# A change to a kernel

A Trainium2 kernel in raw Bass. Each change is traced through the code before it is run; then its result is given, and at the end why.

## The inputs

From the reference program:

~~~python
kernel_name = 'mk_prb_d1_jaxref_r4_43d43f'
_drawn_inputs = setup_inputs
def setup_inputs(seed: int=0):
    np.random.seed(seed)
    _w = jnp.asarray
    def _L0_attn_setup():
        import jax, jax.numpy as jnp
        import numpy as np
        DIM = 256
        B, S = (4, 1024)
        key = jax.random.key(seed)
        ks = jax.random.split(key, 7)
        s = 1.0 / np.sqrt(DIM)
        return {'x': jax.random.normal(ks[0], (B, S, DIM), dtype=jnp.float32), 'wq': jax.random.uniform(ks[1], (DIM, DIM), minval=-s, maxval=s, dtype=jnp.float32), 'bq': jax.random.uniform(ks[2], (DIM,), minval=-s, maxval=s, dtype=jnp.float32), 'wk': jax.random.uniform(ks[3], (DIM, DIM), minval=-s, maxval=s, dtype=jnp.float32), 'bk': jax.random.uniform(ks[4], (DIM,), minval=-s, maxval=s, dtype=jnp.float32), 'wv': jax.random.uniform(ks[5], (DIM, DIM), minval=-s, maxval=s, dtype=jnp.float32), 'bv': jax.random.uniform(ks[6], (DIM,), minval=-s, maxval=s, dtype=jnp.float32)}
    _L0_attn_in = _L0_attn_setup()
    def _L0_ffn_setup():
        import jax, jax.numpy as jnp
        import numpy as np
        ALPHA = 1.0
        key = jax.random.key(seed)
        ks = jax.random.split(key, 7)
        B, S, IN, OUT = (8, 2048, 256, 256)
        RANK, DDIM, UDIM = (4, 100, 50)
        return {'hidden_states': jax.random.normal(ks[0], (B, S, IN), dtype=jnp.float32), 'W': jax.random.normal(ks[1], (OUT, IN), dtype=jnp.float32) * 0.02, 'b': jax.random.normal(ks[2], (OUT,), dtype=jnp.float32) * 0.02, 'lora_down': jax.random.normal(ks[3], (RANK, DDIM), dtype=jnp.float32) * 0.1, 'lora_up': jax.random.normal(ks[4], (UDIM, RANK), dtype=jnp.float32) * 0.1, 'down_aux': jax.random.normal(ks[5], (DDIM, IN), dtype=jnp.float32) * 0.03, 'up_aux': jax.random.normal(ks[6], (OUT, UDIM), dtype=jnp.float32) * 0.03}
    _L0_ffn_in = _L0_ffn_setup()
    _d = {'L0_attn_x': _L0_attn_in['x'], 'L0_attn_wq': _L0_attn_in['wq'], 'L0_attn_bq': _L0_attn_in['bq'], 'L0_attn_wk': _L0_attn_in['wk'], 'L0_attn_bk': _L0_attn_in['bk'], 'L0_attn_wv': _L0_attn_in['wv'], 'L0_attn_bv': _L0_attn_in['bv'], 'L0_ffn_W': _L0_ffn_in['W'], 'L0_ffn_b': _L0_ffn_in['b'], 'L0_ffn_lora_down': _L0_ffn_in['lora_down'], 'L0_ffn_lora_up': _L0_ffn_in['lora_up'], 'L0_ffn_down_aux': _L0_ffn_in['down_aux'], 'L0_ffn_up_aux': _L0_ffn_in['up_aux']}
    _x0 = _d['L0_attn_x']
    _d['L0_attn_x'] = jax.random.normal(jax.random.fold_in(jax.random.key(seed), 1), (8, 1024, 256), dtype=_x0.dtype)
    del _x0
    return _d
def setup_inputs(seed=0):
    import zlib
    import numpy as np
    out = dict(_drawn_inputs(seed))
    spreads = {}
    factors = {'L0_attn_wq': 4.408,
     'L0_attn_bq': 8.0,
     'L0_attn_wk': 4.331,
     'L0_attn_bk': 64.0,
     'L0_ffn_b': 2.923,
     'L0_ffn_lora_down': 2.965,
     'L0_ffn_lora_up': 3.319,
     'L0_ffn_down_aux': 3.093,
     'L0_ffn_up_aux': 3.071,
     'L0_attn_bv': 3.235}
    for name, (base, spread) in spreads.items():
        noise = np.random.default_rng([zlib.crc32(name.encode()), seed]).standard_normal(out[name].shape)
        drawn = base * np.exp(spread * noise) if base else spread * noise
        out[name] = jnp.asarray(drawn.astype(out[name].dtype))
    for name, factor in factors.items():
        out[name] = (out[name] * factor).astype(out[name].dtype)
    return out
~~~

## The kernel

This version passes the check below. Parts that the changes do not touch are left out, as marked.

~~~python
import concourse.bass as bass
from concourse import mybir
from contextlib import ExitStack
def attention_plus_lora_ffn(
    nc: bass.Bass,
    x: bass.AP,
    x_t_in: bass.AP,
    wq: bass.AP,
    bq: bass.AP,
    wk: bass.AP,
    bk: bass.AP,
    wv_t: bass.AP,
# ... lines 13 to 20 left out
):
# ... lines 22 to 25 left out
    AXIS = mybir.AxisListType.X
    B, S, D = x.shape
    PT = 128
    BANK = 512
    TILES = S // PT
    DT = D // PT
    Q = BANK
    QT = Q // PT
    CHUNKS = S // Q
    RAW = 2
    HELD = TILES - RAW
    ORDER = (4, 5, 6, 7, 2, 3, 0, 1)
    PAIRS = TILES // 2
    ONES = 2
    BLOCK = 32
    QUADS = PT // BLOCK
# ... lines 42 to 45 left out
    DMA = 16
    HALVES = [(h, d) for h in range(2) for d in range(DT)]
    NT = len(HALVES)
    NG = 2 * NT + TILES
    EARLY = 2
# ... lines 51 to 60 left out
    with ctx:
# ... lines 62 to 80 left out
        e_row = sb("e_row", [PT, D])[:, :]
# ... lines 82 to 88 left out
        stat_rows = prod[:, :, :].rearrange("p (s n) d -> p s (n d)", s=2)
        base = [sb(f"base{i}", [PT, TILES, D]) for i in range(2)]
# ... lines 91 to 95 left out
        stat_cols = sb("stat_cols", [PT, 2, TILES, QUADS])
        shift_rstd = [sb(f"shift_rstd{i}", [PT, TILES]) for i in range(2)]
        e_sum = sb("e_sum", [PT, TILES])
        e_row_sum = sb("e_row_sum", [PT, 1])
# ... lines 100 to 107 left out
        v_hi = [sb(f"v_hi{i}", [PT, TILES, D + ONES], f32r) for i in range(2)]
        v_lo = [sb(f"v_lo{i}", [PT, TILES, D], f32r) for i in range(2)]
# ... lines 110 to 116 left out
        p_hi_sb = sb("p_hi", [PT, TILES, Q], f32r)
        p_lo_sb = sb("p_lo", [PT, TILES, Q], f32r)
        p_sum_inv = sb("p_sum_inv", [PT, 2])
# ... lines 120 to 128 left out
        s_ps = [bank(f"s_ps{i}") for i in range(4)]
        o_ps = [bank(f"o_ps{i}") for i in range(2)]
        g_ps = [bank(f"g_ps{i}") for i in range(2)]
        x0_loaded = [sem(f"x0_loaded{j}") for j in range(4)]
        x_loaded = [sem(f"x_loaded{i}") for i in range(2)]
# ... lines 134 to 140 left out
        stored = [sem(f"stored{c}") for c in range(CHUNKS)]
        last_stored = [sem(f"last_stored{i}") for i in range(QT)]
# ... lines 143 to 179 left out
        e_row_sum_made = sem("e_row_sum_made")
# ... lines 181 to 185 left out
        stat_rows_made = sem("stat_rows_made")
# ... lines 187 to 193 left out
        group_done = sem("group_done")
# ... lines 195 to 204 left out
        shifted = sem("shifted")
        p_made = sem("p_made")
        p_hi_made = sem("p_hi_made")
        p_lo_made = sem("p_lo_made")
        last_p_hi_made = sem("last_p_hi_made")
        last_p_lo_made = sem("last_p_lo_made")
        pv_mm = sem("pv_mm")
        inv_made = sem("inv_made")
        out_made = sem("out_made")
        def wait(eng, semaphore, count):
            if count > 0:
                eng.wait_ge(semaphore, count)
        def half(h):
            return slice(h * (S // 2), (h + 1) * (S // 2))
        def two(ap):
            return ap.rearrange("p (t n) -> p t n", t=DT)
        def group_bank(b, k):
            if b == 0 and k < NT:
                return (g_ps + s_ps[0:2])[k]
            if b == 0 and k < 2 * NT:
                return (g_ps + s_ps[2:4])[k - NT]
            if b == 0:
                return o_ps[k % 2]
            return g_ps[k % 2]
        def rstd_count(b, half):
            return b + 2 if b else half + 1
        DVE_XN = tuple(range(3, TILES))
        def xn_count(b, tiles):
            if b == 0:
                return sum(t not in DVE_XN for t in range(tiles))
            return TILES * b + tiles - len(DVE_XN)
# ... lines 236 to 241 stand in the diff
            places = (xt_hi, xt_lo) if parts is p_hi_sb else (v_lo, v_hi)
            flat = places[j // 2][B % 2][:, :, :].rearrange("p t n -> p (t n)")
            return flat[:, j % 2 * 2 * Q:(j % 2 + 1) * 2 * Q].rearrange("p (t q) -> p t q", t=2)
        def s_pair(j):
            return s[:, ORDER[2 * j]:ORDER[2 * j] + 2, :]
        def groups(b, k):
            return NG * min(b, EARLY) + (NG - NT) * max(b - EARLY, 0) + k + 1 - (NT if b >= EARLY else 0)
        V_GROUPS = {0: (8, 9), 1: (10, 11), 2: (12, 13), 3: (14, 15)}
        FIRST = [{0: (0, 1), 1: (2, 3), 2: (4, 5), 3: (6, 7)}, V_GROUPS]
        LATER = [{1: (4, 5), 2: (6, 7)}, V_GROUPS]
        def groups_at(b, c, place):
# ... lines 253 to 264 stand in the diff
            sp.dma_start(wk_sb, rows(wk)).then_inc(wk_loaded, DMA)
            for j in range(4):
                n = TILES // 4
                sp.dma_start(x_sb[0][:, j * n:(j + 1) * n, :],
                             x_v[0, :, j * n * D:(j + 1) * n * D].rearrange("p (n d) -> p n d", d=D))\
                  .then_inc(x0_loaded[j], DMA)
                if j == 1:
                    sp.dma_start(wq_sb, rows(wq)).then_inc(wq_loaded, DMA)
            sp.dma_start(wv_t_sb, rows(wv_t)).then_inc(vw_loaded, DMA)
            sp.dma_start(ffn_t_sb, rows(ffn_w_t)).then_inc(vw_loaded, DMA)
            sp.dma_start(bv_all, row_for_all(bv)).then_inc(bias_loaded, DMA)
            sp.dma_start(ffn_b_all, row_for_all(ffn_b)).then_inc(bias_loaded, DMA)
            def load(b):
                if b > 1:
                    if b - 2 < EARLY:
# ... lines 280 to 285 left out
                sp.dma_start(x_sb[b % 2][:, :, :], x_v[b, :, :].rearrange("p (n d) -> p n d", d=D))\
                  .then_inc(x_loaded[b % 2], DMA)
            def load_t(b):
                if b == EARLY:
                    sp.wait_ge(group_mm, groups(EARLY - 1, NT - 1))
                    sp.wait_ge(prod_made, TILES // 2 * EARLY)
                else:
                    sp.wait_ge(xt_lo_made, 2 * (b - EARLY))
                sp.dma_start(x_t[:, :, :], x_t_v[b, :, :, :]).then_inc(x_t_loaded, DMA)
            def store(b, c):
                sp.wait_ge(out_made, TILES * b + QT * (c + 1))
                t = slice(QT * c, QT * (c + 1))
                sp.dma_start(out_v[b, :, t, :], base[b % 2][:, t, :]).then_inc(stored[c], DMA)
# ... lines 299 to 307 left out
            for t in range(TILES - QT, TILES):
                sp.wait_ge(out_made, TILES * (B - 1) + t + 1)
                sp.dma_start(out_v[B - 1, :, t, :], base[(B - 1) % 2][:, t, :]).then_inc(last_stored[t % QT], DMA)
            for c in range(CHUNKS):
                sp.wait_ge(stored[c], DMA * (B - (c == CHUNKS - 1)))
            for tile_stored in last_stored:
                sp.wait_ge(tile_stored, DMA)
        @block.gpsimd
        def _(pool):
# ... lines 317 to 321 left out
            nc.gpsimd.affine_select(out=identity[:, :], in_=identity[:, :], compare_op=ALU.not_equal, fill=1.0,
                                    base=0, pattern=[[-1, PT]], channel_multiplier=1).then_inc(identity_made, 1)
            for v in v_hi:
                nc.gpsimd.memset(v[:, :, D:D + ONES].bitcast(f32), 1.0).then_inc(ones_made, 1)
            pool.wait_ge(zeroed, 4)
            def make_rstd(b, half):
# ... lines 328 to 332 left out
                elif b > EARLY:
                    pool.wait_ge(stat_cols_made, QUADS * QUADS * (b - EARLY - 1))
                    pool.wait_ge(e_scaled_made, b - EARLY - 1)
                    pool.wait_ge(e_shift_made, b - EARLY - 1)
# ... lines 337 to 339 left out
                count = rstd_count(b, half)
# ... lines 341 to 345 left out
                pool.wait_ge(var_eps_made, count)
                nc.gpsimd.tensor_tensor(rstd[b % 2][:, t], var_eps[:, t], minus_half[:, t], ALU.pow)\
                  .then_inc(rstd_made, 1)
                pool.wait_ge(minus_mean_made, count)
                pool.wait_ge(rstd_made, count)
                nc.gpsimd.tensor_tensor(shift_rstd[b % 2][:, t], minus_mean[b % 2][:, t], rstd[b % 2][:, t], ALU.mult)\
                  .then_inc(shift_rstd_made, 1)
            def make_x_bias(b):
                for c in range(CHUNKS):
                    wait(pool, stored[c], DMA * (b - 1))
# ... lines 356 to 358 left out
            def make_prod(b):
                wait(pool, e_sum_made, TILES * b)
# ... lines 361 to 366 left out
            def make_raw_prod(b):
                pool.wait_ge(x_loaded[b % 2], DMA * ((b + 1) // 2))
                pool.wait_ge(x_t_normed, 2 * (b - EARLY + 1))
# ... lines 370 to 373 left out
            def make_e_raw(b):
                pool.wait_ge(e_sum_made, TILES * (b + 1))
                pool.wait_ge(e_row_sum_made, 1)
                wait(pool, e_made, b if b > EARLY else 0)
# ... lines 378 to 380 left out
                pool.wait_ge(e_scaled_made, b - EARLY + 1)
                pool.wait_ge(e_shift_made, b - EARLY + 1)
                nc.gpsimd.tensor_tensor(e_raw[:, :], e_scaled[:, :], e_shift[:, :], ALU.add).then_inc(e_raw_made, 1)
            def norm_x_t(b, h):
                n = 2 * (b - EARLY) + h + 1
                if h == 0:
                    pool.wait_ge(x_t_loaded, DMA * (b - EARLY + 1))
                    pool.wait_ge(stat_rows_made, 2 * (b - EARLY + 1))
# ... lines 389 to 394 left out
            def make_xt_lo(b, h):
                pool.wait_ge(xt_hi_made, 2 * (b - EARLY) + h + 1)
# ... lines 397 to 399 left out
            def make_p_lo(g, pairs=PAIRS):
                for j in range(pairs):
                    pool.wait_ge(p_hi_made, PAIRS * g + j + 1)
                    nc.gpsimd.tensor_tensor(p_pair(g, p_lo_sb, j), s_pair(j), p_pair(g, p_hi_sb, j).bitcast(f32),
                                            ALU.subtract).then_inc(p_lo_made, 1)
            def shift_raw(g):
                pool.wait_ge(raw_made, RAW * (g + 1))
                pool.wait_ge(top_made, g + 1)
                wait(pool, p_lo_made, PAIRS * g)
# ... lines 409 to 415 left out
            pool.wait_ge(bias_loaded, 2 * DMA)
            nc.gpsimd.tensor_tensor(bias_all[:, :], bv_all, ffn_b_all, ALU.add).then_inc(bias_made, 1)
# ... lines 418 to 455 left out
        def _(act):
            with nc.allow_non_contiguous_dma(reason="a few hundred words of biases and LoRA factors"):
                act.dma_start(bq_col[:, :], column(bq)).then_inc(b_qk_loaded, DMA)
                act.dma_start(bk_col[:, :], column(bk)).then_inc(b_qk_loaded, DMA)
                act.dma_start(lora_down_t[:, :], lora_down.rearrange("r d -> d r")).then_inc(lora_loaded, DMA)
                act.dma_start(lora_up_t[:, :], lora_up.rearrange("u r -> r u")).then_inc(lora_loaded, DMA)
            act.dma_start(down_aux_sb, down_aux).then_inc(lora_loaded, DMA)
            act.dma_start(up_aux_t, up_aux_t_in).then_inc(lora_loaded, DMA)
            def make_xn(b, tiles):
                act.wait_ge(shift_rstd_made, rstd_count(b, tiles[0] * 2 // TILES))
                wait(act, group_mm, NG * (b - 1) + NT if b else 0)
                wait(act, prod_made, TILES // 2 * b)
                for n in tiles:
                    nc.scalar.activation(xn[:, n, :], x_sb[b % 2][:, n, :], ACT.Identity,
                                         bias=shift_rstd[b % 2][:, n:n + 1], scale=rstd[b % 2][:, n:n + 1]).then_inc(xn_made, 1)
            def make_group_hi(b, k):
                act.wait_ge(group_mm, groups(b, k))
                ps = group_bank(b, k)
                if k < NT:
                    h, d = HALVES[k]
                    nc.scalar.activation(xt_hi[b % 2][:, d, half(h)], ps[:, :], ACT.Copy).then_inc(group_hi_made, 1)
                elif k < 2 * NT:
                    h, d = HALVES[k - NT]
                    nc.scalar.activation(zt_hi[:, d, half(h)], ps[:, :], ACT.Identity,
                                         bias=z_bias[:, d:d + 1]).then_inc(group_hi_made, 1)
                else:
                    n = k - 2 * NT
                    nc.scalar.activation(v_hi[b % 2][:, n, 0:D], ps[:, 0:D], ACT.Copy).then_inc(group_hi_made, 1)
            def make_groups_hi(b, c, place):
                for k in groups_at(b, c, place):
                    make_group_hi(b + 1, k)
# ... lines 487 to 492 left out
            def make_e(b):
                act.wait_ge(e_sum_made, TILES * (b + 1))
                if b >= EARLY:
                    act.wait_ge(e_raw_made, b - EARLY + 1)
                nc.scalar.activation(e[b % 2][:, :], e_raw[:, :] if b >= EARLY else e_sum[:, :], ACT.Identity,
                                     bias=e_const).then_inc(e_made, 1)
            def make_stat_cols(b):
                act.wait_ge(rstd_made, rstd_count(b, 0))
                act.wait_ge(minus_mean_made, rstd_count(b, 0))
                wait(act, stat_rows_made, 2 * (b - EARLY))
# ... lines 503 to 507 left out
            def make_xt_hi(b, h):
                act.wait_ge(x_t_normed, 2 * (b - EARLY) + h + 1)
                if h == 0:
                    act.wait_ge(score_mm, TILES * CHUNKS * (b - 1))
# ... lines 512 to 514 left out
            def make_raw(g, n):
                act.wait_ge(tile_max_made, TILES * g + n + 1)
                wait(act, raw_shifted, g)
                nc.scalar.activation(raw[:, n, :], score_bank(n)[:, :], ACT.Copy).then_inc(raw_made, 1)
            def make_p(g, i):
                n = ORDER[i]
                b = g // CHUNKS
                if i < HELD:
                    act.wait_ge(shifted, HELD * g + i + 1)
# ... lines 524 to 526 left out
            def make_p_hi(g, j):
                act.wait_ge(p_made, TILES * g + 2 * j + 2)
                if j == 0:
                    wait(act, pv_mm, QT * g if g < LAST else TILES * (B - 1))
                nc.scalar.activation(p_pair(g, p_hi_sb, j), s_pair(j), ACT.Copy).then_inc(p_hi_made, 1)
            act.wait_ge(wk_loaded, DMA)
            nc.scalar.activation(wk_hi, wk_sb, ACT.Copy).then_inc(wk_hi_made, 1)
            act.wait_ge(wq_loaded, DMA)
            nc.scalar.activation(wq_hi, wq_sb, ACT.Copy).then_inc(wq_hi_made, 1)
            make_xn(0, range(DVE_XN[0]))
            act.wait_ge(a_mm, 1)
            nc.scalar.activation(a_hi[:, :, :], two(s_ps[2][:, :]), ACT.Copy, scale=SCALE).then_inc(a_hi_made, 1)
            for k in range(DT):
                make_group_hi(0, k)
            act.wait_ge(low_rank_mm, 1)
            nc.scalar.activation(low_rank, o_ps[0][0:RANK, 0:D], ACT.Copy).then_inc(low_rank_made, 1)
            for k in range(DT, NT):
                make_group_hi(0, k)
            act.wait_ge(vw_loaded, 2 * DMA)
            nc.scalar.activation(vf_hi[:, :, 0:D], wv_t_sb, ACT.Copy).then_inc(wv_hi_made, 1)
            act.wait_ge(b_parts_made, 1)
            for i in range(NT):
                make_group_hi(0, NT + i)
                if i == 0:
                    act.wait_ge(mid_rank_mm, 1)
                    nc.scalar.activation(mid_rank, o_ps[0][0:UDIM, D:2 * D], ACT.Copy).then_inc(mid_rank_made, 1)
                make_e_sum(0, range(2 * i, 2 * i + 2))
            make_e(0)
            act.wait_ge(ffn_summed, 1)
# ... lines 556 to 577 stand in the diff
            make_p(0, 7)
            make_p_hi(0, 3)
            make_raw(1, 1)
            for g in range(LAST):
                b, c = divmod(g, CHUNKS)
                later = c == 1 and b + 2 < B
                if g > 0:
# ... lines 585 to 587 left out
                    make_groups_hi(b, c, 0)
# ... lines 589 to 591 left out
                if c == 0 and b + 2 < B:
# ... lines 593 to 595 left out
                if g + 1 == LAST:
                    make_p_hi(LAST, 0)
                make_groups_hi(b, c, 1)
# ... lines 599 to 615 left out
        def _(dve):
            dve.wait_ge(b_qk_loaded, 2 * DMA)
# ... lines 618 to 620 left out
            def make_stats(b, tiles):
                wait(dve, mean_var_made, TILES * b)
                for n in tiles:
                    nc.vector.bn_stats(stats[:, n, :], x_sb[b % 2][:, n, :]).then_inc(stats_made, 1)
            def make_mean_var(b, tiles=range(TILES)):
                dve.wait_ge(stats_made, TILES * b + tiles.stop)
                wait(dve, shift_rstd_made, b + 1 if b else 0)
                for n in tiles:
                    nc.vector.bn_aggr(mean_var[:, n, :], stats[:, n, :]).then_inc(mean_var_made, 1)
            def make_group_lo(b, k):
                dve.wait_ge(group_hi_made, groups(b, k))
                ps = group_bank(b, k)
                if k < NT:
                    h, d = HALVES[k]
                    nc.vector.tensor_tensor(xt_lo[b % 2][:, d, half(h)], ps[:, :],
                                            xt_hi[b % 2][:, d, half(h)].bitcast(f32), ALU.subtract)\
                      .then_inc(group_done, 1)
                elif k < 2 * NT:
                    h, d = HALVES[k - NT]
                    nc.vector.scalar_tensor_tensor(zt_lo[:, d, half(h)], ps[:, :], z_bias[:, d:d + 1],
                                                   zt_hi[:, d, half(h)].bitcast(f32), ALU.add, ALU.subtract)\
                      .then_inc(group_done, 1)
                else:
                    n = k - 2 * NT
                    nc.vector.tensor_tensor(v_lo[b % 2][:, n, :], ps[:, 0:D], v_hi[b % 2][:, n, 0:D].bitcast(f32),
                                            ALU.subtract).then_inc(v_lo_made, 1)
                    if n == 0:
                        dve.wait_ge(x_bias_made, b + 1)
                    nc.vector.tensor_tensor(base[b % 2][:, n, :], ps[:, D:2 * D], base[b % 2][:, n, :], ALU.add)\
                      .then_inc(group_done, 1)
# ... lines 651 to 663 stand in the diff
                if n == 0:
                    dve.wait_ge(e_made, b + 1)
                    wait(dve, shifted, HELD * g)
                    wait(dve, raw_shifted, g)
                    nc.vector.tensor_scalar(tile_max[:, :], score_bank(n)[:, :], e[b % 2][:, 0:1], None, ALU.add)\
                      .then_inc(tile_max_made, 1)
                else:
# ... lines 671 to 683 stand in the diff
                                            AXIS, ALU.max)\
                      .then_inc(quads_gathered, 1)
# ... lines 686 to 696 stand in the diff
            def shift(g, i):
                n = ORDER[i]
                if i == 0:
                    dve.wait_ge(top_made, g + 1)
                if i % 2 == 0:
                    wait(dve, p_lo_made, PAIRS * (g - 1) + i // 2 + 1 if g else 0)
                nc.vector.tensor_tensor(s[:, n, :], score_bank(n)[:, :], top[:, :], ALU.subtract).then_inc(shifted, 1)
            def make_last_p(j):
                if j == 1:
                    dve.wait_ge(p_hi_made, PAIRS * LAST + 2)
                else:
                    dve.wait_ge(p_made, TILES * LAST + 2 * j + 2)
                    nc.vector.tensor_copy(p_pair(LAST, p_hi_sb, j), s_pair(j)).then_inc(last_p_hi_made, 1)
                    dve.wait_ge(last_p_hi_made, j - 1)
                nc.vector.tensor_tensor(p_pair(LAST, p_lo_sb, j), s_pair(j), p_pair(LAST, p_hi_sb, j).bitcast(f32),
# ... lines 712 to 721 stand in the diff
            for j in range(2):
                dve.wait_ge(x0_loaded[j], DMA)
                make_stats(0, range(j * TILES // 4, (j + 1) * TILES // 4))
            make_mean_var(0, range(TILES // 2))
            dve.wait_ge(wq_hi_made, 1)
            nc.vector.tensor_tensor(wq_lo, wq_sb, wq_hi.bitcast(f32), ALU.subtract).then_inc(wq_lo_made, 1)
            for j in range(2, 4):
                dve.wait_ge(x0_loaded[j], DMA)
                make_stats(0, range(j * TILES // 4, (j + 1) * TILES // 4))
            make_mean_var(0, range(TILES // 2, TILES))
            def make_first_xn(tiles):
                for n in tiles:
                    dve.wait_ge(shift_rstd_made, 1 + n * 2 // TILES)
                    nc.vector.tensor_scalar(xn[:, n, :], x_sb[0][:, n, :], rstd[0][:, n:n + 1], shift_rstd[0][:, n:n + 1],
                                            ALU.mult, ALU.add).then_inc(first_xn_made, 1)
            make_first_xn(DVE_XN[0:1])
            dve.wait_ge(e_row_mm, 1)
            nc.vector.tensor_scalar(e_row, s_ps[3][:, 0:D], SCALE, None, ALU.mult).then_inc(e_row_made, 1)
            dve.wait_ge(b_parts_mm, 1)
            nc.vector.tensor_scalar(b_parts[:, :], o_ps[1][:, 0:DT + 1], SCALE, None, ALU.mult)\
# ... lines 742 to 744 left out
            nc.vector.scalar_tensor_tensor(a_lo[:, :, :].rearrange("p t n -> p (t n)"), s_ps[2][:, :], SCALE,
                                           a_hi[:, :, :].rearrange("p t n -> p (t n)").bitcast(f32),
                                           ALU.mult, ALU.subtract).then_inc(a_lo_made, 1)
            for k in range(NT):
                make_group_lo(0, k)
            dve.wait_ge(b_parts_made, 1)
            dve.wait_ge(x_loaded[1], DMA)
            for k in range(NT, 2 * NT):
                make_group_lo(0, k)
                make_stats(1, range(2 * (k - NT), 2 * (k - NT) + (2 if k < 2 * NT - 1 else 0)))
            dve.wait_ge(delta_mm, 1)
            nc.vector.tensor_tensor(ffn_t_sb, two(o_ps[1][:, :]), ffn_t_sb, ALU.add).then_inc(ffn_summed, 1)
            make_tile_max(0, 0)
            make_tile_max(0, 1)
            make_stats(1, range(TILES - 2, TILES))
# ... lines 760 to 817 stand in the diff
                make_out(b, c * QT + 2)
                if c == 1 and b + 3 < B:
# ... lines 820 to 829 stand in the diff
            def split_products(ps, left_hi, left_lo, right_hi, right_lo):
                for d in range(DT):
                    nc.tensor.matmul(ps, left_hi(d), right_hi(d), start=(d == 0), stop=False)
                    nc.tensor.matmul(ps, left_hi(d), right_lo(d), start=False, stop=False)
                    mm = nc.tensor.matmul(ps, left_lo(d), right_hi(d), start=False, stop=(d == DT - 1))
                return mm
            def group(b, k, shifts=0):
                ps = group_bank(b, k)
                i = b % 2
                if b > 0:
                    pe.wait_ge(group_done, max(groups(b, k) - 2, NG))
                    if shifts:
                        pe.wait_ge(shifted, shifts + k % 2)
                if k < NT:
                    h, d = HALVES[k]
                    if d == 0 and b == 0:
                        pe.wait_ge(xn_made, xn_count(0, (h + 1) * TILES // 2))
                        pe.wait_ge(first_xn_made, sum(t < (h + 1) * TILES // 2 for t in DVE_XN))
                    elif d == 0:
                        pe.wait_ge(xn_made, xn_count(b, (h + 1) * TILES // 2))
                    for n in range(TILES // 2):
                        mm = nc.tensor.transpose(ps[:, n * PT:(n + 1) * PT],
                                                 xn[:, h * TILES // 2 + n, d * PT:(d + 1) * PT], identity[:, :])
                elif k < 2 * NT:
                    h, d = HALVES[k - NT]
                    if b < EARLY:
                        pe.wait_ge(group_done, groups(b, DT * (h + 1) - 1))
                    else:
                        pe.wait_ge(xt_lo_made, 2 * (b - EARLY) + h + 1)
                    o = slice(d * PT, (d + 1) * PT)
                    mm = split_products(ps[:, :], lambda d: a_hi[:, d, o], lambda d: a_lo[:, d, o],
                                        lambda d: xt_hi[i][:, d, half(h)], lambda d: xt_lo[i][:, d, half(h)])
                else:
                    n = k - 2 * NT
                    if b == 0:
                        wait(pe, group_done, 2 * NT + n - 1 if n > 1 else 0)
                    t = slice(n * PT, (n + 1) * PT)
                    mm = split_products(ps[:, :], lambda d: xt_hi[i][:, d, t], lambda d: xt_lo[i][:, d, t],
                                        lambda d: vf_hi[:, d, :], lambda d: vf_lo[:, d, :])
                mm.then_inc(group_mm, 1)
            def groups_of_next(b, c, place):
                for k in groups_at(b, c, place):
                    group(b + 1, k, HELD * (CHUNKS * b + c + 1) + 1 if place else 0)
            def scores(g, n):
                b, c = divmod(g, CHUNKS)
                i = b % 2
                q = slice(c * Q, (c + 1) * Q)
                if c == 0 and n in (0, TILES // 2):
                    pe.wait_ge(group_done, groups(b, NT + DT - 1 if n == 0 else 2 * NT - 1))
                if n < RAW:
                    wait(pe, shifted, HELD * (g - 1) + 3 + n if g else 0)
                elif n < 4:
                    wait(pe, shifted, HELD * (g - 1) + 3 + n if g else 0)
# ... lines 883 to 918 stand in the diff
                mm = nc.tensor.matmul(s_ps[3][:, 0:D], bq_wide[:, o, :], wk_sb[:, o, :],
                                      start=(o == 0), stop=(o == DT - 1))
            mm.then_inc(e_row_mm, 1)
            pe.wait_ge(b_qk_loaded, 2 * DMA)
            for o in range(DT):
                nc.tensor.matmul(o_ps[1][:, DT:DT + 1], bq_wide[:, o, :], bk_col[:, o:o + 1],
                                 start=(o == 0), stop=(o == DT - 1))
            pe.wait_ge(wq_loaded, DMA)
            for d in range(DT):
                for o in range(DT):
                    mm = nc.tensor.matmul(o_ps[1][:, d:d + 1], wq_sb[:, o, d * PT:(d + 1) * PT],
                                          bk_col[:, o:o + 1], start=(o == 0), stop=(o == DT - 1))
            mm.then_inc(b_parts_mm, 1)
            pe.wait_ge(wk_lo_made, 1)
            pe.wait_ge(wq_lo_made, 1)
            for d in range(DT):
                o_d = slice(d * PT, (d + 1) * PT)
                mm = split_products(s_ps[2][:, d * D:(d + 1) * D],
                                    lambda o: wk_hi[:, o, o_d], lambda o: wk_lo[:, o, o_d],
                                    lambda o: wq_hi[:, o, :], lambda o: wq_lo[:, o, :])
            mm.then_inc(a_mm, 1)
            pe.wait_ge(lora_loaded, 4 * DMA)
            nc.tensor.matmul(o_ps[0][0:RANK, 0:D], lora_down_t[:, :], down_aux_sb,
                             start=True, stop=True).then_inc(low_rank_mm, 1)
            pe.wait_ge(identity_made, 1)
            for k in range(NT):
                group(0, k)
            pe.wait_ge(a_lo_made, 1)
            pe.wait_ge(e_row_made, 1)
            for k in range(NT, 2 * NT):
                group(0, k)
                if k == NT:
                    pe.wait_ge(low_rank_made, 1)
                    nc.tensor.matmul(o_ps[0][0:UDIM, D:2 * D], lora_up_t[:, :], low_rank,
                                     start=True, stop=True).then_inc(mid_rank_mm, 1)
            pe.wait_ge(b_parts_made, 1)
            scores(0, 0)
            pe.wait_ge(mid_rank_made, 1)
            for d in range(DT):
# ... lines 958 to 977 stand in the diff
                for n in range(TILES):
                    scores(g + 1, n)
                    if n == 1:
                        groups_of_next(b, c, 0)
                for u in range(QT):
# ... lines 983 to 990 stand in the diff
def kernel(**inputs):
    import numpy as _np
    import concourse.bacc as _bacc
    from concourse import mybir as _mybir
    from concourse.bass_utils import run_bass_kernel_spmd as _run
    nc = _bacc.Bacc("TRN2", target_bir_lowering=False, num_devices=1)
# ... lines 997 to 1011 left out
~~~

## The check

Each version is built for the chip and then run in the instruction-level simulator with its race detector on. The run must end, and the outputs must be finite and agree with the reference within bounds. A version can fail by a data race, a semaphore race, a deadlock, NaN or inf, wrong values, a read of memory that it has not written, or a refusal by the build. The simulator fills memory that was never written with NaN and refuses most reads of bytes that still belong to an earlier tile.

## Change 1, to the kernel above

~~~diff
--- before.py
+++ after.py
@@ -236,6 +236,10 @@
         LAST = CHUNKS * B - 1
         def score_bank(n):
             return (s_ps + g_ps + s_ps[0:RAW])[n]
+        def sum_bank(b, t):
+            if TILES * b + t < TILES * B - QT:
+                return o_ps[t % 2]
+            return (s_ps[0:2] + o_ps)[t % QT]
         def p_pair(g, parts, j):
             if g < LAST:
                 return parts[:, ORDER[2 * j]:ORDER[2 * j] + 2, :]
@@ -253,12 +257,13 @@
             if b + 1 == B:
                 return ()
             return (FIRST if b + 1 < EARLY else LATER)[c].get(place, ())
-        def groups_begun(g):
+        def groups_begun(g, n):
             b, c = divmod(g, CHUNKS)
             count = groups(b, NG - 1)
-            for turn, place in [(t, p) for t in range(c) for p in range(4)] + [(c, 0)]:
-                count += len(groups_at(b, turn, place))
-            return count
+            for turn in range(c):
+                for place in range(4):
+                    count += len(groups_at(b, turn, place))
+            return count + sum(k % 2 <= n % 2 for k in groups_at(b, c, 0))
         block = ctx.enter_context(nc.Block())
         @block.sync
         def _(sp):
@@ -556,22 +561,20 @@
             nc.scalar.activation(vf_hi[:, :, D:2 * D], ffn_t_sb, ACT.Copy).then_inc(ffn_hi_made, 1)
             make_raw(0, 0)
             make_raw(0, 1)
-            for n in range(4):
+            make_xn(1, range(TILES))
+            for n in range(6):
                 make_group_hi(0, 2 * NT + n)
-                make_xn(1, range(2 * n, 2 * n + 2))
-            make_group_hi(0, 2 * NT + 4)
-            make_group_hi(0, 2 * NT + 5)
             make_p(0, 0)
             make_group_hi(0, 2 * NT + 6)
             make_p(0, 1)
             make_p_hi(0, 0)
+            make_group_hi(0, 2 * NT + 7)
             make_p(0, 2)
-            make_group_hi(0, 2 * NT + 7)
             make_p(0, 3)
             make_p_hi(0, 1)
+            make_groups_hi(0, 0, 0)
             make_p(0, 4)
             make_p(0, 5)
-            make_groups_hi(0, 0, 0)
             make_raw(1, 0)
             make_p_hi(0, 2)
             make_p(0, 6)
@@ -651,13 +654,11 @@
             def make_groups_lo(b, c, place):
                 for k in groups_at(b, c, place):
                     make_group_lo(b + 1, k)
-            def make_stat_rows(b):
+            def make_stat_row(b, i):
                 dve.wait_ge(stat_cols_made, QUADS * QUADS * (b - EARLY + 1))
                 dve.wait_ge(e_sum_made, TILES * b)
-                for i in range(2):
-                    nc.vector.transpose(stat_rows[:, i, :], stat_cols[:, i, :, :].rearrange("p n r -> p (n r)")
-                                        .unsqueeze(2).to_broadcast([PT, S // BLOCK, BLOCK]))\
-                      .then_inc(stat_rows_made, 1)
+                nc.vector.transpose(stat_rows[:, i, :], stat_cols[:, i, :, :].rearrange("p n r -> p (n r)")
+                                    .unsqueeze(2).to_broadcast([PT, S // BLOCK, BLOCK])).then_inc(stat_rows_made, 1)
             def make_tile_max(g, n):
                 b = g // CHUNKS
                 dve.wait_ge(score_mm, TILES * g + n + 1)
@@ -671,13 +672,14 @@
                     dve.wait_ge(tile_max_made, TILES * g + n)
                     nc.vector.scalar_tensor_tensor(tile_max[:, :], score_bank(n)[:, :], e[b % 2][:, n:n + 1],
                                                    tile_max[:, :], ALU.add, ALU.max).then_inc(tile_max_made, 1)
-            def make_block_max(g):
+            def make_max_t(g):
                 dve.wait_ge(tile_max_made, TILES * (g + 1))
                 nc.vector.transpose(tile_max_t[:, :], tile_max[:, :]).then_inc(max_t_made, 1)
+            def make_block_max(g):
                 dve.wait_ge(max_t_made, g + 1)
                 nc.vector.tensor_reduce(quad_max[:, 0, :], tile_max_t[:, :].rearrange("p (j k) -> p j k", k=BLOCK),
                                         AXIS, ALU.max).then_inc(block_max_made, 1)
-            def make_top(g):
+            def make_max_col(g):
                 dve.wait_ge(block_max_made, g + 1)
                 for r in range(1, QUADS):
                     nc.vector.tensor_reduce(quad_max[0:BLOCK, r, :], quad_max[r * BLOCK:(r + 1) * BLOCK, 0, :].unsqueeze(2),
@@ -686,11 +688,13 @@
                 dve.wait_ge(quads_gathered, (QUADS - 1) * (g + 1))
                 nc.vector.tensor_reduce(max_col[0:BLOCK, :], quad_max[0:BLOCK, :, :].rearrange("p r j -> p j r"),
                                         AXIS, ALU.max).then_inc(max_col_made, 1)
+            def spread_max_col(g):
                 dve.wait_ge(max_col_made, g + 1)
                 for r in range(1, QUADS):
                     nc.vector.tensor_reduce(max_col[r * BLOCK:(r + 1) * BLOCK, :], max_col[0:BLOCK, :].unsqueeze(2),
                                             AXIS, ALU.max)\
                       .then_inc(quads_spread, 1)
+            def make_top(g):
                 dve.wait_ge(quads_spread, (QUADS - 1) * (g + 1))
                 nc.vector.transpose(top[:, :], max_col[:, :].unsqueeze(2).to_broadcast([PT, Q // BLOCK, BLOCK]))\
                   .then_inc(top_made, 1)
@@ -712,10 +716,11 @@
                                         ALU.subtract).then_inc(last_p_lo_made, 1)
             def make_out(b, t):
                 i = t % 2
+                o = sum_bank(b, t)
                 dve.wait_ge(pv_mm, TILES * b + t + 1)
-                nc.vector.reciprocal(p_sum_inv[:, i:i + 1], o_ps[i][:, D:D + 1]).then_inc(inv_made, 1)
+                nc.vector.reciprocal(p_sum_inv[:, i:i + 1], o[:, D:D + 1]).then_inc(inv_made, 1)
                 dve.wait_ge(inv_made, TILES * b + t + 1)
-                nc.vector.scalar_tensor_tensor(base[b % 2][:, t, :], o_ps[i][:, 0:D], p_sum_inv[:, i:i + 1],
+                nc.vector.scalar_tensor_tensor(base[b % 2][:, t, :], o[:, 0:D], p_sum_inv[:, i:i + 1],
                                                base[b % 2][:, t, :], ALU.mult, ALU.add).then_inc(out_made, 1)
             dve.wait_ge(wk_hi_made, 1)
             nc.vector.tensor_tensor(wk_lo, wk_sb, wk_hi.bitcast(f32), ALU.subtract).then_inc(wk_lo_made, 1)
@@ -760,58 +765,68 @@
             make_mean_var(1)
             make_tile_max(0, 2)
             make_tile_max(0, 3)
+            nc.vector.tensor_reduce(e_row_sum[:, :], e_row, AXIS, ALU.add).then_inc(e_row_sum_made, 1)
+            dve.wait_ge(x_loaded[0], DMA)
+            for n in range(4, TILES):
+                make_tile_max(0, n)
+                make_stats(EARLY, range(2 * n - TILES, 2 * n - TILES + (2 if n < TILES - 1 else 0)))
+            make_max_t(0)
             make_group_lo(0, 2 * NT)
+            make_block_max(0)
             make_group_lo(0, 2 * NT + 1)
-            dve.wait_ge(x_loaded[0], DMA)
-            make_stats(EARLY, range(1))
-            make_tile_max(0, 4)
-            make_stats(EARLY, range(1, 2))
-            make_tile_max(0, 5)
-            make_stats(EARLY, range(2, 4))
+            make_max_col(0)
             make_group_lo(0, 2 * NT + 2)
-            make_stats(EARLY, range(4, 5))
+            spread_max_col(0)
             make_group_lo(0, 2 * NT + 3)
-            make_stats(EARLY, range(5, 6))
-            make_tile_max(0, 6)
-            make_tile_max(0, 7)
-            make_block_max(0)
+            make_top(0)
             make_group_lo(0, 2 * NT + 4)
-            make_top(0)
+            shift(0, 0)
             make_group_lo(0, 2 * NT + 5)
-            for i in range(3):
+            shift(0, 1)
+            shift(0, 2)
+            make_group_lo(0, 2 * NT + 6)
+            for i in range(3, HELD):
                 shift(0, i)
-            make_group_lo(0, 2 * NT + 6)
-            shift(0, 3)
-            shift(0, 4)
             make_group_lo(0, 2 * NT + 7)
-            shift(0, 5)
-            make_stats(EARLY, range(6, TILES))
+            make_stats(EARLY, range(TILES - 2, TILES))
             make_mean_var(EARLY)
-            nc.vector.tensor_reduce(e_row_sum[:, :], e_row, AXIS, ALU.add).then_inc(e_row_sum_made, 1)
             for g in range(LAST):
                 b, c = divmod(g, CHUNKS)
                 if g > 0:
                     make_out((g - 1) // CHUNKS, (g - 1) % CHUNKS * QT + QT - 1)
                     make_groups_lo((g - 1) // CHUNKS, (g - 1) % CHUNKS, 3)
+                if b + 2 < B and c == 1:
+                    make_stat_row(b + 2, 0)
                 make_tile_max(g + 1, 0)
                 make_tile_max(g + 1, 1)
+                if b + 2 < B and c == 1:
+                    make_stat_row(b + 2, 1)
                 make_groups_lo(b, c, 0)
-                if b + 2 < B and c == 1:
-                    make_stat_rows(b + 2)
                 for n in range(2, TILES):
                     make_tile_max(g + 1, n)
+                make_max_t(g + 1)
                 make_block_max(g + 1)
+                make_max_col(g + 1)
+                spread_max_col(g + 1)
                 make_top(g + 1)
                 if g + 1 == LAST:
                     make_out(b, c * QT)
                 shift(g + 1, 0)
                 shift(g + 1, 1)
-                if g + 1 < LAST:
+                if g + 1 == LAST:
+                    shift(g + 1, 2)
+                    make_out(b, c * QT + 1)
+                    for i in range(3, HELD):
+                        shift(g + 1, i)
+                else:
                     make_out(b, c * QT)
-                for i in range(2, HELD):
-                    shift(g + 1, i)
-                make_out(b, c * QT + 1)
+                    for i in range(2, HELD):
+                        shift(g + 1, i)
+                    if g > 0:
+                        make_out(b, c * QT + 1)
                 make_groups_lo(b, c, 1)
+                if g == 0:
+                    make_out(b, c * QT + 1)
                 if c == 1 and b + 3 < B:
                     dve.wait_ge(x_loaded[(b + 3) % 2], DMA * ((b + 4) // 2))
                     make_stats(b + 3, range(TILES // 2))
@@ -820,10 +835,12 @@
                     make_stats(b + 3, range(TILES // 2, TILES))
                     make_mean_var(b + 3)
                 if g + 1 == LAST:
-                    for j in range(1, PAIRS):
-                        make_last_p(j)
+                    make_last_p(1)
+                    make_out(b, c * QT + 3)
+                    make_last_p(2)
+                    make_last_p(3)
                 make_groups_lo(b, c, 2)
-            for t in range(TILES - QT - 1, TILES):
+            for t in range(TILES - QT, TILES):
                 make_out(B - 1, t)
         @block.tensor
         def _(pe):
@@ -883,36 +900,54 @@
                     if g == 0:
                         pe.wait_ge(group_done, NT + n + 1)
                 elif n < 6:
-                    pe.wait_ge(group_done, groups_begun(g - 1) if g else 2 * NT)
+                    pe.wait_ge(group_done, groups_begun(g - 1, n) if g else 2 * NT)
                 else:
                     pe.wait_ge(raw_made, RAW * g + n - 5)
                     pe.wait_ge(tile_max_made, TILES * g + n - 5)
                 k = slice(n * PT, (n + 1) * PT)
                 split_products(score_bank(n)[:, :], lambda d: zt_hi[:, d, k], lambda d: zt_lo[:, d, k],
                                lambda d: xt_hi[i][:, d, q], lambda d: xt_lo[i][:, d, q]).then_inc(score_mm, 1)
+            def add_pair(g, u, j):
+                b, c = divmod(g, CHUNKS)
+                i = b % 2
+                q = slice(u * PT, (u + 1) * PT)
+                o = sum_bank(b, c * QT + u)
+                for m in range(2):
+                    n = ORDER[2 * j + m]
+                    first, last = (j, m) == (0, 0), (j, m) == (PAIRS - 1, 1)
+                    hi, lo = p_pair(g, p_hi_sb, j)[:, m, q], p_pair(g, p_lo_sb, j)[:, m, q]
+                    nc.tensor.matmul(o[:, 0:D + ONES], hi, v_hi[i][:, n, :], start=first, stop=False)
+                    nc.tensor.matmul(o[:, 0:D], hi, v_lo[i][:, n, :], start=False, stop=False)
+                    mm = nc.tensor.matmul(o[:, 0:D + ONES], lo, v_hi[i][:, n, :], start=False, stop=last)
+                return mm
             def p_times_v(g, u):
                 b, c = divmod(g, CHUNKS)
-                i = b % 2
-                t = c * QT + u
                 if c == 0 and u == 0:
                     pe.wait_ge(v_lo_made, TILES * (b + 1))
                     pe.wait_ge(group_done, groups(b, NG - 1))
-                wait(pe, out_made, TILES * b + t - 1)
-                q = slice(u * PT, (u + 1) * PT)
-                o = o_ps[u % 2]
+                wait(pe, out_made, TILES * b + c * QT + u - 1)
                 for j in range(PAIRS):
-                    if u == 0 and g == LAST and j > 0:
-                        pe.wait_ge(last_p_lo_made, j)
-                    elif u == 0:
+                    if u == 0:
                         pe.wait_ge(p_lo_made, PAIRS * g + j + 1)
-                    for m in range(2):
-                        n = ORDER[2 * j + m]
-                        first, last = (j, m) == (0, 0), (j, m) == (PAIRS - 1, 1)
-                        hi, lo = p_pair(g, p_hi_sb, j)[:, m, q], p_pair(g, p_lo_sb, j)[:, m, q]
-                        nc.tensor.matmul(o[:, 0:D + ONES], hi, v_hi[i][:, n, :], start=first, stop=False)
-                        nc.tensor.matmul(o[:, 0:D], hi, v_lo[i][:, n, :], start=False, stop=False)
-                        mm = nc.tensor.matmul(o[:, 0:D + ONES], lo, v_hi[i][:, n, :], start=False, stop=last)
+                    mm = add_pair(g, u, j)
                 mm.then_inc(pv_mm, 1)
+            def last_p_times_v():
+                for j in range(PAIRS // 2):
+                    for u in range(QT):
+                        if j == 0 and u == 0:
+                            pe.wait_ge(p_lo_made, PAIRS * LAST + 1)
+                            pe.wait_ge(shifted, HELD * LAST + 4)
+                        if j == 0 and u >= 2:
+                            pe.wait_ge(out_made, TILES * B - QT + u - 3)
+                        if j > 0 and u == 0:
+                            pe.wait_ge(last_p_lo_made, j)
+                        add_pair(LAST, u, j)
+                for u in range(QT):
+                    for j in range(PAIRS // 2, PAIRS):
+                        if u == 0:
+                            pe.wait_ge(last_p_lo_made, j)
+                        mm = add_pair(LAST, u, j)
+                    mm.then_inc(pv_mm, 1)
             pe.wait_ge(bq_spread, DT)
             pe.wait_ge(wk_loaded, DMA)
             for o in range(DT):
@@ -958,20 +993,12 @@
                 mm = nc.tensor.matmul(o_ps[1][:, d * D:(d + 1) * D], mid_rank[:, d * PT:(d + 1) * PT], up_aux_t,
                                       start=True, stop=True)
             mm.then_inc(delta_mm, 1)
-            for n in range(1, 4):
+            for n in range(1, TILES):
                 scores(0, n)
             pe.wait_ge(wv_lo_made, 1)
             pe.wait_ge(ffn_lo_made, 1)
             pe.wait_ge(ones_made, 2)
-            for n in range(2):
-                group(0, 2 * NT + n)
-            scores(0, 4)
-            scores(0, 5)
-            for n in range(2, 4):
-                group(0, 2 * NT + n)
-            scores(0, 6)
-            scores(0, 7)
-            for n in range(4, TILES):
+            for n in range(TILES):
                 group(0, 2 * NT + n)
             for g in range(LAST):
                 b, c = divmod(g, CHUNKS)
@@ -983,8 +1010,7 @@
                     p_times_v(g, u)
                     if u > 0:
                         groups_of_next(b, c, u)
-            for u in range(QT):
-                p_times_v(LAST, u)
+            last_p_times_v()
 _INS = ["L0_attn_x", "L0_attn_wq", "L0_attn_bq", "L0_attn_wk", "L0_attn_bk", "L0_attn_wv", "L0_attn_bv",
         "L0_ffn_W", "L0_ffn_b", "L0_ffn_lora_down", "L0_ffn_lora_up", "L0_ffn_down_aux", "L0_ffn_up_aux"]
 _TRANSPOSED = ("L0_attn_wv", "L0_ffn_W", "L0_ffn_up_aux")
~~~

### Trace

1. Hunks in order.
- `sum_bank`: tiles 4..7 of the last batch go to s_ps[0], s_ps[1], o_ps[0], o_ps[1].
- `groups_begun(g, n)`: now counted per g_ps bank.
- ACT start: xn(1) moved ahead of V groups 8..15; groups_hi(0,0,0) ahead of p(0,4).
- `make_stat_row`: one half per call, moved.
- Block max, max column, spread and top are split into separate helpers.
- `make_out` reads `sum_bank`.
- DVE start is reordered: tile_max(0,4..7) before V groups, `e_row_sum` earlier.
- DVE loop: make_out moved; last-chunk order changed.
- PE: `add_pair`, `last_p_times_v`; scores(0,1..7) before all V groups.

2. `groups_begun`. Does score 4 start over a live group? For g-1=0, groups(0,15)=16 and groups_at(0,0,0)=(0,1): n=4 gives 17, n=5 gives 18. group(1,0) uses g_ps[0] and is group_done 17; group(1,1) uses g_ps[1] and is 18. For c=1 the groups are (8,9), again even then odd, after every place of turn 0. For LATER, place 0 of turn 0 is empty and the count is groups(b,15), with the g_ps shifts of g-1 covered by `HELD * (g - 1) + 3 + n`, which reaches 6 at n=3. Each bank is covered.

3. PE start. scores(0,2) and (0,3) wait group_done 7 and 8; scores 4 and 5 wait 8; scores 6 and 7 wait raw_made and tile_max_made 1 and 2, since they reuse s_ps[0:2]. None needs a V group. V groups use o_ps[k%2]; group n>1 waits group_done 8+n-1, so n=2 waits 9. The o_ps[1] delta read is behind ffn_summed and the ffn_lo_made wait; the o_ps[0] mid-rank read is behind mid_rank_made.

4. Start across engines. ACT makes hi 8..13, p0, hi14, p1, p_hi0, hi15, p2, p3. DVE makes lo8..lo12 between the steps of top, then shift0, lo13, shift1, shift2, lo14, shifts 3..5, lo15. hi14 needs group(0,14), which needs group_done 13 (lo12), and p0 needs shift0, after lo12: fine. hi15 needs group_done 14 (lo13), and p1 needs shift1, after lo13: fine. lo14 needs hi14, which needs only shifted 1. groups_hi(0,0,0) needs PE groups (1,0),(1,1), behind scores(1,1) (shifted 4) and group_done 16 (lo15, which needs hi15, already issued). No cycle. group(1,0) has `shifts`=0, but group_done 16 comes after shift(0,0) and shift(0,1) on DVE, a strict FIFO by the Trainium skill's PSUM page, so g_ps is free.

5. xn(1) earlier: it waits shift_rstd_made 3, group_mm 4, prod_made 4. mean_var(1) precedes tile_max(0,2) on DVE and needs no V group. The printed producers close it; the Pool body order is partly left out.

6. Stats of batch 2: n=4,5,6,7 give ranges (0,2),(2,4),(4,6),(6,6), then (6,8): all eight. They wait mean_var_made 16 and x_loaded[0] of 16. That load wait now precedes lo8 and lo9. The conditions inside `load` are left out; the batch-0 readers of x_sb[0] that are printed (stats, xn, first_xn) need no V group.

7. `e_row_sum` reads e_row. Is e_row complete? PE waits e_row_made before group(0,4), ACT then makes that group's hi, and DVE waits on it in make_group_lo(0,4), before this read. Closed.

8. Stat rows. stat_rows aliases prod; the row waits e_sum_made TILES*b', so its readers are finished. That count equals what make_e(b+1) needs, and tile_max(g+1,0) at c=1 needs e_made for b+1 anyway. The other wait is stat_cols_made, now ahead of tile_max(g+1,0). ACT's call of make_stat_cols is in left-out lines. Were it behind make_raw(g+1,1), a cycle would appear; the printed waits of make_stat_cols are on rstd, minus_mean and an earlier stat_rows count, none of which needs tile_max(g+1,0). PE reaches groups 8,9 after scores(g+1,1) without that tile_max. Nothing printed shows a cycle.

9. DVE loop. For g=0, groups_lo(0,0,1) comes before out(0,1). PE runs u=1 then groups place 1 (shifted 7 and 8, both done), then u=2 waiting out_made 1, u=3 waiting out_made 2. No dependence of the groups on out 2. For g>0 the former order holds.

10. Last chunk, B=8, LAST=15. Old contents: s_ps[0] holds score 6 and s_ps[1] score 7, shifted as i=2 and i=3. PE waits `shifted, HELD * LAST + 4`=94, i.e. shifts 0..3. ACT's raw reads were waited on before scores 6 and 7. o_ps[0] at u=2 waits out_made 64-4+2-3=59, which is tile 2 (counts 57..60 are tiles 0..3); u=3 waits 60, tile 3. Right banks.

11. Could this hang? DVE: out0, shifts 0..2, out1 (pv_mm 58, p_times_v(14,1), which waits out_made 56), shifts 3..5, out2, last_p(1), out3, last_p(2), last_p(3). p_times_v(14,3) waits out_made 58, already given. last_p(1) waits p_hi_made 62 from ACT, fed by shifts. PE j=0 u=3 waits out3, issued before last_p(2); PE j=2 waits last_p_lo_made 2. No cycle. Each u ends with one pv_mm: 61..64, matching make_out(7,4..7).

12. Data of the last product. j=0 comes from p_lo_made 61, j=1,2,3 from last_p_lo_made 1,2,3. start is at (j,m)=(0,0), stop at (3,1), each u in its own bank, so no first matmul clears another's bits, which the PSUM page ties to one bank x quadrant. All 258 columns are covered by the start.

13. p_sum_inv column 0: reciprocal t=6 overwrites what t=4 read, with no out_made wait through PE now. Is the read over? DVE waited inv_made for t=5 before its product, and reciprocal t=5 follows product t=4 in the FIFO; the same in-order reasoning already serves v_lo's bank read before group_done. Closed.

14. Nothing printed fails. The riskiest new access is the product into s_ps[0] and s_ps[1], closed by `pe.wait_ge(shifted, HELD * LAST + 4)`. The remaining doubt is a cycle through the unseen place of make_stat_cols or the load conditions. The forecast is a pass.

Verdict before the run: it passes the check (chance of passing: 80 in 100).

### Result

The version passed the check. It also gave the right result on a Trainium2 chip.

## Why change 1 passed

A near version deadlocked:

~~~text
DeadlockException: Deadlock detected!
simulate(): machine quiescent with 48 timeline(s) still parked — deadlock:
  core 0 I-131: parked on SemWait { wait: SyncWait { sync_type: semaphore, id: 189, ant_name: Some("out_made"), wait_mode: sem_ge_imm, wait_value: Some(61), wait_reg: None }, receive_overhead_ns: 0 }
  core 0 I-3239: parked on SemWait { wait: SyncWait { sync_type: semaphore, id: 187, ant_name: Some("pv_mm"), wait_mode: sem_ge_imm, wait_value: Some(61), wait_reg: None }, receive_overhead_ns: 7 }
[cut]
~~~

From that version to this one:

~~~diff
--- before.py
+++ after.py
@@ -939,5 +939,5 @@
                             pe.wait_ge(shifted, HELD * LAST + 4)
                         if j == 0 and u >= 2:
-                            pe.wait_ge(out_made, TILES * B - QT + u - 1)
+                            pe.wait_ge(out_made, TILES * B - QT + u - 3)
                         if j > 0 and u == 0:
                             pe.wait_ge(last_p_lo_made, j)
~~~

The riskiest place is the last product. `last_p_times_v` opens four sums together, in `s_ps[0]`, `s_ps[1]`, `o_ps[0]` and `o_ps[1]`, and each gets its `pv_mm` increment only after `j` = 2 and 3.

With B = 8, TILES = 8 and QT = 4, `TILES * B - QT + u - 3` is 59 for u = 2 and 60 for u = 3. Those counts are `make_out(7, 2)` and `make_out(7, 3)`, the last readers of `o_ps[0]` and `o_ps[1]` before they are reused. Both need only products of g = 14, and `make_out(b, c * QT + 3)` stands before `make_last_p(2)`, so the wait can be met.

The near version had `u - 1`: 61 and 62. Count 61 is `make_out(7, 4)`, which waits `pv_mm` 61, and that increment comes later in the same PE routine. The message shows both halves, `out_made` 61 and `pv_mm` 61. The code gives the rule: a bank's wait must cover its previous reader, and must not need a reader of the sum being built.

The two `s_ps` banks need no `out_made` wait. `pe.wait_ge(shifted, HELD * LAST + 4)` is 94, which covers shifts of scores 6 and 7, their last readers.

The trace in hindsight. The forecast was right. Steps 10 and 11 decided it: they gave 59 and 60, matched them to tiles 2 and 3, and followed the DVE order to `make_out` of tile 3. Step 12 closed the separate banks and start flags. The counts of steps 2 to 13 agree with the code.

Steps 5, 6 and 8 rested partly on left-out lines: the Pool body, the conditions in `load`, and where ACT calls `make_stat_cols`. The passing run settles that these close no cycle and raise no race in the simulator. The chip run gave the right result; by itself it does not prove that no race is possible there.

To carry over. When a change interleaves several accumulations and signals each only at the end, convert every bank-reuse wait to the tile whose output it counts, and check that this output does not need a sum still being built.
